# A change to a kernel

A Trainium2 kernel in Tile. Each change is traced through the code before it is run; then its result is given, and at the end why.

## The inputs

From the reference program:

~~~python
kernel_name = 'mk_adaln_ffn_d1_seqx_r2_178a76'
~~~

The reference program's inputs, by name, type and shape:

~~~text
x: float32 [2, 2048, 512]
cond_1024: float32 [2, 512]
L0_cond_weight: float32 [512, 512]
L0_ffn_gate_w: float32 [2, 512]
L0_ffn_w1: float32 [2, 512, 2048]
L0_ffn_b1: float32 [2, 2048]
L0_ffn_w2: float32 [2, 2048, 512]
L0_ffn_b2: float32 [2, 512]
L0_ffn_sw1: float32 [512, 2048]
L0_ffn_sb1: float32 [2048]
L0_ffn_sw2: float32 [2048, 512]
L0_ffn_sb2: float32 [512]
~~~

## The kernel

This version passes the check below. Parts that the changes do not touch are left out, as marked.

~~~python
import math
from contextlib import ExitStack
import concourse.bass as bass
import concourse.tile as tile
from concourse import mybir
from concourse.bass import ts
from concourse._compat import with_exitstack
F32 = mybir.dt.float32
I32 = mybir.dt.int32
AF = mybir.ActivationFunctionType
ALU = mybir.AluOpType
@with_exitstack
def kernel_body(
    ctx: ExitStack,
    tc: tile.TileContext,
    xT: bass.AP,
    x: bass.AP,
    condT: bass.AP,
    cw: bass.AP,
    gate: bass.AP,
    w1: bass.AP,
    w2: bass.AP,
# ... lines 23 to 27 left out
):
    nc = tc.nc
    P = 128
    D, N = xT.shape
    B = condT.shape[2]
    E = gate.shape[0]
    H = sw1.shape[1]
    assert E == 2
    KD = D // P
    K2 = KD // 2
    T = 512
    NT = N // T
    TPB = NT // B
    NB = N // P
    HC = H // P
    H2 = HC // 2
    GC = 4
    NG = H // (GC * P)
    U = 2 * T
    NU = N // U
    NLARGE = NU - 1
    MID = NLARGE * U
    MID2 = MID + T
    SMALL = MID2 + 2 * P
    NSMALL = 3
    L = SMALL + NSMALL * P
    NS = L // P
    SCALE = 1.0 / math.sqrt(D)
    EPS = 1e-8
    TIE = 2.0 ** -25
# ... lines 58 to 60 left out
    const = ctx.enter_context(tc.tile_pool(name="const", bufs=1))
    wpool = ctx.enter_context(tc.tile_pool(name="wpool", bufs=3))
    work = ctx.enter_context(tc.tile_pool(name="work", bufs=1))
    dram = ctx.enter_context(tc.tile_pool(name="dram", bufs=1, space=bass.MemoryType.DRAM))
    psum = ctx.enter_context(tc.tile_pool(name="psum", bufs=4, space=bass.MemoryType.PSUM))
    def bank(tag, name):
        return psum.tile([P, T], F32, tag=tag, name=name)
    def io(name, shape=None):
        return work.tile(shape or [P, D], F32, tag="io", name=name, bufs=4)
    zs_all = work.tile([P, 7, K2, T], F32, tag="zs", name="zs_all")
    B11, T1, T2, T4, B21, B22, B12 = range(7)
    def zslot(i, W=T):
        return zs_all[:, i].rearrange("p k w -> p (k w)")[:, : K2 * W].rearrange("p (k w) -> p k w", k=K2)
    zD = dram.tile([N + P, D], F32, name="zD")
    zTD = [dram.tile([P, KD, U], F32, name=f"zTD{u}") for u in range(NU)]
    accD = dram.tile([N + P, D], F32, name="accD")
    s1S = dram.tile([1, H2, P, 4, K2, P], F32, name="s1S")
    s2S = dram.tile([1, 4, P, H2, D // 2], F32, name="s2S")
    s1E = dram.tile([E, H2, P, 4, K2, P], F32, name="s1E")
    s2E = dram.tile([E, 4, P, H2, D // 2], F32, name="s2E")
    H4 = H2 // 2
    LV = ("A11", "A12", "A22", "S1", "S2", "S3", "S4")
    w2S = dram.tile([1, 7, P, 4, H4, P], F32, name="w2S")
    w2E = dram.tile([E, 7, P, 4, H4, P], F32, name="w2E")
    zeroR = dram.tile([E, D], F32, name="zeroR")
    zeroC = dram.tile([E, P, KD], F32, name="zeroC")
    cond_sb = const.tile([P, KD, B], F32, name="cond_sb")
    nc.sync.dma_start(cond_sb, condT)
    cw_sb = wpool.tile([P, KD, D], F32, tag="w2", name="cw_sb")
    cw_v = cw.rearrange("(k p) o -> p k o", p=P)
    xT_v = xT.rearrange("(k p) n -> p k n", p=P)
    xt = {}
    def load_xT(u):
        xt[u] = work.tile([P, KD, U], F32, tag=f"h{u % 2}", name=f"xt{u}")
        for t in range(2):
            nc.sync.dma_start(xt[u][:, :, ts(t, T)], xT_v[:, :, u * U + t * T : u * U + (t + 1) * T])
    ones = const.tile([P, P], F32, name="ones")
    nc.vector.memset(ones, 1.0)
    xt[0] = work.tile([P, KD, U], F32, tag="h0", name="xt0")
    half = K2 * P
    for k in range(K2):
        nc.sync.dma_start(cw_sb[:, k, :half], cw_v[:, k, :half])
        nc.scalar.dma_start(xt[0][:, k, :T], xT_v[:, k, :T])
    nc.sync.dma_start(cw_sb[:, K2:, :half], cw_v[:, K2:, :half])
    nc.scalar.dma_start(xt[0][:, K2:, :T], xT_v[:, K2:, :T])
    nc.sync.dma_start(cw_sb[:, :, half:], cw_v[:, :, half:])
    nc.scalar.dma_start(xt[0][:, :K2, T:], xT_v[:, :K2, T:U])
    nc.sync.dma_start(xt[0][:, K2:, T:], xT_v[:, K2:, T:U])
    b1_sb = const.tile([P, E + 1, HC], F32, name="b1_sb")
    nc.scalar.dma_start(b1_sb, b1T.rearrange("e p c -> p e c"))
    b2_sb = wpool.tile([P, D], F32, tag="w1", name="b2_sb")
    nc.scalar.dma_start(b2_sb[: E + 1, :], b2)
    load_xT(1)
    gate_sb = wpool.tile([P, E, D], F32, tag="w1", name="gate_sb")
    nc.sync.dma_start(gate_sb, gate.unsqueeze(0).to_broadcast([P, E, D]))
    idle = bank("pa", "idle")
    for _ in range(9):
        nc.tensor.matmul(idle[:, :P], ones, ones, start=True, stop=True)
    ident = const.tile([P, P], F32, name="ident")
    nc.gpsimd.memset(ident, 0.0)
    nc.gpsimd.affine_select(
        out=ident, in_=ident, compare_op=ALU.not_equal, fill=1.0,
        base=0, pattern=[[-1, P]], channel_multiplier=1,
    )
    before = const.tile([P, P], F32, name="before")
    nc.gpsimd.memset(before, 0.0)
    nc.gpsimd.affine_select(
        out=before, in_=before, compare_op=ALU.is_ge, fill=1.0,
        base=0, pattern=[[-1, P]], channel_multiplier=1,
    )
    zero_rows = io("zero_rows")
    nc.vector.memset(zero_rows, 0.0)
    nc.gpsimd.dma_start(zD[N:, :], zero_rows)
    nc.gpsimd.dma_start(accD[N:, :], zero_rows)
    tok_i = const.tile([P, NB], I32, name="tok_i")
    nc.gpsimd.iota(tok_i, pattern=[[P, NB]], base=0, channel_multiplier=1)
    tok_f = const.tile([P, NB], F32, name="tok_f")
    nc.vector.tensor_copy(tok_f, tok_i)
    col_i = const.tile([P, P], I32, name="col_i")
    nc.gpsimd.iota(col_i, pattern=[[1, P]], base=0, channel_multiplier=0)
    col_f = const.tile([P, P], F32, name="col_f")
    nc.vector.tensor_copy(col_f, col_i)
    pad_f = const.tile([P, 1], F32, name="pad_f")
    nc.vector.tensor_scalar(pad_f, tok_f[:, :1], float(N + 1), None, add)
    def sums(o, a11, a12, a21, a22):
        s1, s2, s3, s4 = o
        nc.vector.tensor_add(s1, a21, a22)
        nc.vector.tensor_sub(s2, s1, a11)
        nc.vector.tensor_sub(s3, a11, a21)
        nc.vector.tensor_sub(s4, a12, s2)
    ys = const.tile([P, KD, B], F32, name="ys")
    nc.vector.tensor_scalar_mul(ys, cond_sb, SCALE)
    cws = work.tile([P, B, KD, D], F32, tag="O", name="cws")
    def modulate(b, parts=(slice(0, D),)):
        for part in parts:
            for k in range(KD):
                nc.vector.tensor_scalar_mul(cws[:, b, k, part], cw_sb[:, k, part], ys[:, k, b : b + 1])
    def halves(w):
        return [w[:, j * K2 : (j + 1) * K2, i * K2 * P : (i + 1) * K2 * P] for i in range(2) for j in range(2)]
    def sums0(b, tile):
        sums([tile[:, i] for i in range(4)], *halves(cws[:, b]))
        return tile
    modulate(0, (slice(0, half), slice(half, D)))
    cwS = {0: sums0(0, wpool.tile([P, 4, K2, K2 * P], F32, tag="w2", name="cwS0"))}
    ys2 = const.tile([P, KD, B], F32, name="ys2")
    nc.vector.tensor_mul(ys2, ys, ys)
    cw2 = wpool.tile([P, KD, D], F32, tag="w2", name="cw2")
    dd = const.tile([P, KD, B], F32, name="dd")
    bsum = const.tile([P, KD], F32, name="bsum")
    def modulation_parts():
        for k in range(KD):
            nc.scalar.activation(cw2[:, k, :], cw_sb[:, k, :], AF.Square)
        var = const.tile([P, KD, B], F32, name="var")
        pd = bank("po", "pd")
        for k in range(KD):
            nc.tensor.matmul(pd[:B, :D], ys2[:, k, :], cw2[:, k, :], start=(k == 0), stop=(k == KD - 1))
        vr = work.tile([P, D], F32, tag="zrow", name="vr", bufs=2)
        nc.vector.tensor_scalar_add(vr[:B, :], pd[:B, :D], EPS)
        yield
        pv = bank("po", "pv")
        for o in range(KD):
            nc.tensor.transpose(pv[:, ts(o, B)], vr[:B, ts(o, P)], ident[:B, :B])
        nc.vector.tensor_copy(var.rearrange("p k b -> p (k b)"), pv[:, : KD * B])
        root = const.tile([P, KD, B], F32, name="root")
        nc.scalar.activation(root, var, AF.Sqrt)
        d0 = const.tile([P, KD, B], F32, name="d0")
        nc.vector.reciprocal(d0, root)
        nt = const.tile([P, KD, B], F32, name="nt")
        nc.vector.tensor_mul(nt, d0, d0)
        nc.vector.tensor_mul(nt, nt, var)
        nc.vector.tensor_scalar(nt, nt, -0.5, 1.5, ALU.mult, add)
        nc.vector.tensor_mul(dd, d0, nt)
        yield
        pb = bank("po", "pb")
        for o in range(KD):
            nc.tensor.matmul(
                pb[:, o : o + 1], b2_sb[: E + 1, ts(o, P)], ones[: E + 1, :1], start=True, stop=True
            )
        nc.vector.tensor_copy(bsum, pb[:, :KD])
        yield
    modulation = modulation_parts()
    gdiff = work.tile([P, D], F32, tag="zrow", name="gdiff", bufs=2)
    def job1(e, c):
        r = work.tile([P, KD, 2, P], F32, tag="cr", name="r1", bufs=2)
        for i in range(2):
            nc.gpsimd.dma_start(
                r[:, :, i, :], w1[e][:, ts(c + i * H2, P)].rearrange("(k p) h -> p k h", p=P)
            )
        def make():
            o = work.tile([P, 4, K2, P], F32, tag="zp", name="o1")
            lo, hi = slice(0, K2), slice(K2, KD)
            sums([o[:, i] for i in range(4)], r[:, lo, 0], r[:, hi, 0], r[:, lo, 1], r[:, hi, 1])
            nc.sync.dma_start(s1E[e, c], o)
        return make
    def split_twice(todo):
        def load(src, q, *_):
            r = wpool.tile([P, 4, D], F32, tag="w2", name="jobr")
            nc.gpsimd.dma_start(r, src.rearrange("(j k q p) d -> q p (j k) d", p=P, q=H4, k=2)[q])
            return r
        def group(l0, x, y):
            s2_, s3_, s1_, s4_ = (y[:, l0 : l0 + x(0, 0).shape[1], i] for i in range(4))
            sums((s1_, s2_, s3_, s4_), x(0, 0), x(1, 0), x(0, 1), x(1, 1))
        def keep(dst, q, l0, n, y):
            for i in range(4):
                nc.sync.dma_start(dst[l0 : l0 + n].rearrange("l p m q d -> q m p l d")[q, i], y[:, :, i])
        held = load(*todo[0])
        yield
        a, b = slice(0, D // 2), slice(D // 2, D)
        for i, (src, q, dst, store, then) in enumerate(todo):
            r = held
            S = wpool.tile([P, 4, 2, D // 2], F32, tag="w2", name="jobs")
            sums([S[:, i] for i in range(4)], r[:, 0:2, a], r[:, 2:4, a], r[:, 0:2, b], r[:, 2:4, b])
            for k in range(2):
                nc.sync.dma_start(store.rearrange("s p (k q) d -> q k p s d", q=H4)[q, k], S[:, :, k])
            yield
            for l in (0, 2):
                y = work.tile([P, 2, 4, P], F32, tag="cs", name="y", bufs=2)
                group(0, lambda k, m: S[:, l : l + 2, k, ts(m, P)], y)
                keep(dst, q, 3 + l, 2, y)
            if i + 1 < len(todo):
                held = load(*todo[i + 1])
            yield
            y = S.rearrange("p s k d -> p (s k d)")[:, : 12 * P].rearrange("p (l m d) -> p l m d", l=3, m=4)
            rj = r.rearrange("p (j k) d -> p j k d", k=2)
            group(0, lambda k, m: rj[:, :, k, ts(m, P)], y)
            group(2, lambda k, m: rj[:, 1:2, k, D // 2 + m * P : D // 2 + (m + 1) * P], y)
            keep(dst, q, 0, 3, y)
            if then:
                yield
                then(q, r)
            yield
    part = {}
    rb1 = const.tile([P, E, HC], F32, name="rb1")
    nc.vector.tensor_scalar_max(rb1, b1_sb[:, :E, :], 0.0)
    zero_late = []
    def zeros_add(e, q, r):
        if q == 0:
            part[e] = work.tile([P, D], F32, tag="zrow", name=f"part{e}", bufs=2)
        for i in range(4):
            s = rb1[:, e, i * H4 + q : i * H4 + q + 1]
            if q == 0 and i == 0:
                nc.vector.tensor_scalar_mul(part[e], r[:, i, :], s)
            else:
                nc.vector.scalar_tensor_tensor(part[e], r[:, i, :], s, part[e], ALU.mult, add)
        if q == H4 - 1:
            zero_late.append(lambda: zeros_end(e))
    def zeros_end(e):
        pc = bank("pa", f"pcr{e}")
        nc.tensor.matmul(pc[:1, :D], ones[:, :1], part[e], start=True, stop=True)
        row = io(f"crow{e}")
        nc.vector.tensor_copy(row[:1, :], pc[:1, :D])
        nc.gpsimd.dma_start(zeroR[1 - e].unsqueeze(0), row[:1, :])
        pc = bank("pa", f"pcc{e}")
        for o in range(KD):
            nc.tensor.matmul(pc[:, o : o + 1], part[e][:, ts(o, P)], ones[:, :1], start=True, stop=True)
        col = const.tile([P, KD], F32, name=f"ccol{e}")
        nc.vector.tensor_copy(col, pc[:, :KD])
        nc.gpsimd.dma_start(zeroC[1 - e], col)
    class Jobs:
        def __init__(self, jobs):
            self.jobs, self.make = jobs, None
        def step(self, more=True):
            make, self.make = self.make, (self.jobs.pop(0)() if self.jobs and more else None)
            if make:
                make()
    expert_jobs = Jobs([lambda e=e, c=c: job1(e, c) for e in range(E) for c in range(H2)])
    split_jobs = [(sw2, q, w2S[0], s2S[0], None) for q in range(H4)]
    for e in range(E):
        split_jobs += [
            (w2[e], q, w2E[e], s2E[e], lambda q, r, e=e: zeros_add(e, q, r)) for q in range(H4)
        ]
    def split_hooks(n):
        steps = split_twice([split_jobs.pop(0) for _ in range(n)])
        def step():
            for f in zero_late[:]:
                zero_late.remove(f)
                f()
            next(steps, None)
        hooks = {c: [step] for c in range(H2 - 1)}
        hooks.update({("in", c): [step] for c in range(H2 - 1)})
        return hooks
    score = const.tile([P, NB], F32, name="score")
    mask = const.tile([P, NB], F32, name="mask")
    zt = {}
    def rows_of(u, j, tag="pa"):
        pt = bank(tag, f"pt{u}_{j}")
        for k in range(KD):
            nc.tensor.transpose(pt[:, ts(k, P)], zt[u][:, k, ts(j, P)], ident)
        zr = io(f"zr{u}_{j}")
        nc.scalar.copy(zr, pt)
        junk = work.tile([P, D], F32, tag="zp", name=f"junk{u}_{j}")
        c = u * (U // P) + j
        nc.vector.scalar_tensor_tensor(
            junk, zr, 1.0, gdiff, ALU.mult, ALU.mult, accum_out=score[:, c : c + 1],
        )
        nc.gpsimd.dma_start(zD[ts(c, P), :], zr)
    def z_sums(W=T):
        z = [zslot(i, W) for i in range(7)]
        nc.vector.tensor_sub(z[T1], z[B12], z[B11])
        nc.vector.tensor_sub(z[T2], z[B22], z[T1])
        nc.vector.tensor_sub(z[B12], z[B22], z[B12])
        nc.vector.tensor_sub(z[T4], z[B21], z[T2])
    def load_z(u):
        for slot, k, t in ((B11, 0, 0), (B21, K2, 0), (B22, K2, T), (B12, 0, T)):
            nc.gpsimd.dma_start(zslot(slot), zTD[u][:, k : k + K2, t : t + T])
    lo, hi, t0, t1 = slice(0, K2), slice(K2, KD), slice(0, T), slice(T, U)
    def z_unit(u):
        b = u * U // (N // B)
        x_ = xt[u]
        z_ = zt[u] = work.tile([P, KD, U], F32, tag=f"h{2 + u % 2}", name=f"zt{u}")
        rows = list(range(U // P)) if u > 0 else []
        a11, a12, a21, a22 = halves(cws[:, b])
        s1, s2, s3, s4 = (cwS[b][:, i] for i in range(4))
        x11, x12, x21, x22 = x_[:, lo, t0], x_[:, lo, t1], x_[:, hi, t0], x_[:, hi, t1]
        x1, x2, x4 = (
            work.tile([P, K2, T], F32, tag=tag, name=f"x{i}_{u}", bufs=2)
            for i, tag in ((1, "cr"), (2, "cr"), (4, "cs"))
        )
        def product(tag, j, a, x, ps=None):
            start = ps is None
            if rows:
                rows_of(u - 1, rows.pop(0), "po" if j in (6, 7, 4, 3) else "pa")
            if start:
                ps = [bank(tag, f"z{j}_{u}_{i}") for i in range(K2)]
            for k in range(K2):
                for i in range(K2):
                    nc.tensor.matmul(
                        ps[i], a[:, k, ts(i, P)], x[:, k, :],
                        start=(start and k == 0), stop=(k == K2 - 1), skip_group_check=not start,
                    )
            return ps
        def temps(tag):
            return [work.tile([P, T], F32, tag=tag, name=f"z{tag}{u}_{i}", bufs=2) for i in range(K2)]
        def scaled(o, i, k):
            nc.scalar.mul(o, i, dd[:, k, b : b + 1])
        c1, u2, u3 = temps("s1"), temps("u2"), temps("u3")
        p1 = product("po", 1, a11, x11)
        for i in range(K2):
            nc.scalar.copy(c1[i], p1[i])
        nc.vector.tensor_sub(x1, x12, x11)
        nc.vector.tensor_sub(x2, x22, x1)
        nc.vector.tensor_sub(x12, x22, x12)
        nc.vector.tensor_sub(x4, x21, x2)
        product("po", 2, a12, x21, p1)
        if u == 0:
            next(modulation)
        p6 = product("pa", 6, s2, x2)
        for i in range(K2):
            nc.vector.tensor_add(u2[i], p6[i], c1[i])
        if u == 0:
            next(modulation)
        for i in range(K2):
            scaled(z_[:, i, t0], p1[i], i)
        p7 = product("pa", 7, s3, x12)
        for i in range(K2):
            nc.vector.tensor_add(u3[i], p7[i], u2[i])
        if u == 0:
            next(modulation)
        if u == NU - 1:
            z_sums()
            first[0][1]()
        p5 = product("po", 5, s1, x1)
        for i in range(K2):
            nc.vector.tensor_add(z_[:, K2 + i, t1], p5[i], u3[i])
            scaled(z_[:, K2 + i, t1], z_[:, K2 + i, t1], K2 + i)
        if u == 0:
            modulate(1)
        if u == NU - 1:
            first[1][1]()
        if u == 1:
            cwS[1] = sums0(1, wpool.tile([P, 4, K2, K2 * P], F32, tag="w2", name="cwS1"))
        p4 = product("pa", 4, a22, x4)
        for i in range(K2):
            nc.vector.tensor_add(z_[:, K2 + i, t0], p4[i], u3[i])
            scaled(z_[:, K2 + i, t0], z_[:, K2 + i, t0], K2 + i)
        nc.gpsimd.dma_start(zTD[u][:, :, t0], z_[:, :, t0])
        product("po", 3, s4, x22, p5)
        for i in range(K2):
            nc.vector.tensor_add(z_[:, i, t1], p5[i], u2[i])
            scaled(z_[:, i, t1], z_[:, i, t1], i)
        nc.gpsimd.dma_start(zTD[u][:, :, t1], z_[:, :, t1])
        for j in rows:
            rows_of(u - 1, j)
    def shared_a1(c):
        return sw1[:, ts(c, P)].rearrange("(k p) h -> p k h", p=P)
    def made(c):
        w = wpool.tile([P, 14, P], F32, tag="w1", name=f"w1m_{c}")
        a21 = work.tile([P, K2, P], F32, tag="hs", name=f"a21_{c}", bufs=2)
        nc.sync.dma_start(w[:, 0:4, :], shared_a1(c))
        nc.sync.dma_start(w[:, 4:6, :], shared_a1(c + H2)[:, K2:, :])
        nc.sync.dma_start(a21, shared_a1(c + H2)[:, :K2, :])
        def make():
            sums([w[:, 6 + 2 * i : 8 + 2 * i] for i in range(4)], w[:, 0:2], w[:, 2:4], a21, w[:, 4:6])
            nc.gpsimd.dma_start(s1S[0, c].rearrange("p s k h -> p (s k) h"), w[:, 6:14])
        return w, make
    first = []
    for u in range(NU):
        if u == NU - 1:
            first += [made(c) for c in range(2)]
        z_unit(u)
        if u + 2 < NU:
            load_xT(u + 2)
        if u == 0:
            nc.vector.tensor_sub(gdiff, gate_sb[:, 1, :], gate_sb[:, 0, :])
        if u == 1:
            load_z(0)
    def small(name, shape=None, dtype=F32):
        return const.tile(shape or [P, 1], dtype, name=name)
    def sort_parts():
        nc.vector.tensor_scalar(mask, score, TIE, None, ALU.is_gt)
        yield
        pr = bank("pa", "pr")
        nc.tensor.matmul(pr[:, :NB], before, mask, start=True, stop=True)
        r1 = small("r1", [P, NB])
        nc.vector.tensor_copy(r1, pr[:, :NB])
        pc = bank("pa", "pc")
        nc.tensor.matmul(pc[:, :NB], ones, mask, start=True, stop=True)
        tot = small("tot", [P, NB])
        nc.vector.tensor_copy(tot, pc[:, :NB])
        yield
        run = tot
        s = 1
        while s < NB:
            nxt = small(f"run{s}", [P, NB])
            nc.vector.tensor_copy(nxt[:, :s], run[:, :s])
            nc.vector.tensor_add(nxt[:, s:], run[:, s:], run[:, : NB - s])
# ... lines 447 to 471 left out
        NPC = NLARGE + 2 + NSMALL
# ... lines 473 to 481 left out
        def step(acc, r, at, by, name):
            jump = small(name, [P, NB])
            nc.vector.tensor_scalar(jump, r, at, by, ALU.is_ge, ALU.mult)
            nc.vector.tensor_add(acc, acc, jump)
        def line(name, of, by, plus):
            v = small(name)
            nc.vector.tensor_scalar(v, of, by, plus, ALU.mult, add)
            return v
# ... lines 490 to 494 left out
        by = line("by0", ua, -1.0, float(MID + T))
        nc.vector.tensor_sub(by, by, tb)
        step(pos0, r0, ua, by, "j0")
        at = small("at1")
# ... lines 499 to 503 left out
        at = line("at2", ua, -1.0, float(MID))
# ... lines 505 to 525 left out
        yield
        pi = bank("po", "pi")
        G = 4
        for c0 in range(0, NB + G, G):
# ... lines 530 to 535 left out
            if c0 < NB:
                at_lo = io(f"at_lo{c0}", [P, G, P])
                at_hi = io(f"at_hi{c0}", [P, G, NS])
                for i in range(G):
                    c = c0 + i
# ... lines 541 to 556 left out
    def begin_late(n):
        for i in range(min(n, len(late))):
            if not isinstance(late[i], list):
                late[i] = [late[i]()]
    def run_late(n, ahead=2):
        begin_late(n)
        for _ in range(min(n, len(late))):
            late.pop(0)[0]()
        begin_late(ahead)
    def unit(name, W, src, bias, row, hooks, after):
        V = 2 * W
        def half_bank(tag, name):
            return bank(tag, name)[:, :W]
        weights, a2, d2, ws, split = src
        h11, h22, h21, h12 = (
            work.tile([P, H2, W], F32, tag=f"h{i}", name=f"h{i}{name}") for i in range(4)
        )
        Q = W // 2
        def quarter(x):
            return x.rearrange("p k w -> p (k w)").rearrange("p (c q) -> p c q", q=Q)
        places = [quarter(zslot(i, W)) for i in range(7)]
        class Operand:
            def __init__(self, x, at):
                left, right = slice(0, Q), slice(Q, W)
                b11, b12, b21, b22 = x[:, :H4, left], x[:, :H4, right], x[:, H4:, left], x[:, H4:, right]
                t1, t2, t4 = (places[i] for i in at[:3])
                t3 = places[at[3]] if len(at) > 3 else b12
                self.of = {"a11": b11, "S1": t1, "S2": t2, "S3": t3, "a22": t4, "a12": b21, "S4": b22}
                self.sums = [
                    lambda: nc.vector.tensor_sub(t1, b12, b11),
                    lambda: nc.vector.tensor_sub(t2, b22, t1),
                    lambda: nc.vector.tensor_sub(t3, b22, b12),
                    lambda: nc.vector.tensor_sub(t4, b21, t2),
                ]
        if split is not None:
            x1 = Operand(h11, (0, 1, 2, 3))
        last = None
        ws = list(ws) + [weights(c) for c in range(len(ws), 2)]
        for c in range(H2):
# ... lines 596 to 602 left out
            def product(ps, wi, zi, start, stop, w=w):
                for k in range(K2):
                    nc.tensor.matmul(
                        ps, w[:, wi + k, :], zslot(zi, W)[:, k, :],
                        start=(start and k == 0), stop=(stop and k == K2 - 1),
                        skip_group_check=not start,
                    )
            def temp(tag):
                return work.tile([P, W], F32, tag=tag, name=f"{tag}{name}_{c}", bufs=2)
            def relu(o, i, half, c=c):
                hc = c + half * H2
                nc.scalar.activation(o, i, AF.Relu, bias=bias[:, hc : hc + 1], scale=1.0)
            s1, u2, u3 = temp("s1"), temp("u2"), temp("u3")
            p1 = half_bank("pa", f"p1{name}_{c}")
            product(p1, 0, B11, True, True)
            nc.scalar.copy(s1, p1)
            if last is not None:
                last()
            p6 = half_bank("pa", f"p6{name}_{c}")
            product(p6, 8, T2, True, True)
            nc.vector.tensor_add(u2, p6, s1)
            product(p1, 2, B21, False, True)
            relu(h11[:, c, :], p1, 0)
            for f in hooks.get(("in", c), ()):
                f()
            p7 = half_bank("pa", f"p7{name}_{c}")
            product(p7, 10, B12, True, True)
            nc.vector.tensor_add(u3, p7, u2)
            p5 = half_bank("po", f"p5{name}_{c}")
            product(p5, 6, T1, True, True)
            nc.vector.tensor_add(h22[:, c, :], p5, u3)
            relu(h22[:, c, :], h22[:, c, :], 1)
            p4 = half_bank("pa", f"p4{name}_{c}")
            product(p4, 4, T4, True, True)
            nc.vector.tensor_add(h21[:, c, :], p4, u3)
            relu(h21[:, c, :], h21[:, c, :], 1)
            def last(c=c, p5=p5, u2=u2, product=product, relu=relu):
                product(p5, 12, B22, False, True)
                nc.vector.tensor_add(h12[:, c, :], p5, u2)
                relu(h12[:, c, :], h12[:, c, :], 0)
            if c > 0:
# ... lines 644 to 646 left out
        if split is not None:
            for f in x1.sums:
                f()
        last()
        run_late(len(late))
        o_t = work.tile([P, KD, V], F32, tag="O", name=f"o{name}")
        lo, hi, t0, t1 = slice(0, K2), slice(K2, KD), slice(0, W), slice(W, V)
        o11, o12, o21, o22 = o_t[:, lo, t0], o_t[:, lo, t1], o_t[:, hi, t0], o_t[:, hi, t1]
        def at(name):
            for f in hooks.get(name, ()):
                f()
        left, right = slice(0, D // 2), slice(D // 2, D)
        def layer2_once():
            def product(tag, j, wsrc, h, ps=None):
                w = wpool.tile([P, H2, D // 2], F32, tag="w2", name=f"w2{name}_{j}")
                nc.sync.dma_start(w, wsrc)
                start = ps is None
                if start:
                    ps = [half_bank(tag, f"q{j}{name}_{i}") for i in range(K2)]
                for c in range(H2):
                    for i in range(K2):
                        nc.tensor.matmul(
                            ps[i], w[:, c, ts(i, P)], h[:, c, :],
                            start=(start and c == 0), stop=(c == H2 - 1), skip_group_check=not start,
                        )
                return ps
            def block_sums(o, x0, x1):
                for c in range(0, H2, 2):
                    nc.vector.tensor_sub(o[:, c : c + 2, :], x0[:, c : c + 2, :], x1[:, c : c + 2, :])
            def tt(o, ps, v):
                for i in range(K2):
                    nc.vector.tensor_add(o[:, i], ps[i], v[:, i])
            def stt(o, ps, b, v):
                for i in range(K2):
                    nc.vector.scalar_tensor_tensor(o[:, i], ps[i], b[:, i : i + 1], v[:, i], add, add)
            q1 = product("po", 1, a2(0)[:, :, left], h11)
            for i in range(K2):
                nc.scalar.copy(o22[:, i], q1[i])
            at("m0")
            block_sums(h11, h12, h11)
            q3 = product("pa", 3, d2(3), h22)
            for i in range(K2):
                nc.scalar.copy(o12[:, i], q3[i])
            product("po", 2, a2(1)[:, :, left], h21, q1)
            for i in range(K2):
                nc.scalar.activation(o11[:, i], q1[i], AF.Identity, bias=row[:, i : i + 1], scale=1.0)
            block_sums(h12, h22, h12)
            at("m1")
            block_sums(h22, h22, h11)
            q7 = product("pa", 7, d2(2), h12)
            block_sums(h21, h21, h22)
            q6 = product("po", 6, d2(1), h22)
            at("m2")
            tt(o21, q6, o22)
            nc.vector.tensor_add(o12, o12, o21)
            tt(o21, q7, o21)
            q5 = product("po", 5, d2(0), h11)
            at("m3")
            stt(o22, q5, row[:, K2:], o21)
            stt(o12, q5, row[:, :K2], o12)
            q4 = product("pa", 4, a2(1)[:, :, right], h21)
            at("m4")
            stt(o21, q4, row[:, K2:], o21)
        def parts(l):
            if l[0] == "S":
                blocks = d2(int(l[1]) - 1)
            else:
                blocks = a2(int(l[2]) - 1)[:, :, right if l == "A22" else left]
            return blocks, split(LV.index(l))
        def layer2_twice():
            c1, c2 = (work.tile([P, K2, W], F32, tag="cr", name=f"c{i}{name}", bufs=2) for i in range(2))
            places.append(quarter(c1))
            def difference(o, x0, x1):
                return [
                    lambda c=c: nc.vector.tensor_sub(o[:, c : c + 2, :], x0[:, c : c + 2, :], x1[:, c : c + 2, :])
                    for c in range(0, H2, 2)
                ]
            x3, x2 = Operand(h22, (4, 5, 6, 7)), Operand(h21, (0, 1, 2, 3))
            x5, x7 = Operand(h11, (4, 5, 6, 7)), Operand(h12, (1, 2, 3))
            x6, x4 = Operand(h22, (4, 5, 6)), Operand(h21, (1, 2, 3))
            def plus(o, x, b=None):
                if b is None:
                    return [lambda: nc.vector.tensor_add(o, o, x)]
                return [
                    lambda i=i: nc.vector.scalar_tensor_tensor(
                        o[:, i], o[:, i], b[:, i : i + 1], x[:, i], add, add
                    )
                    for i in range(K2)
                ]
            def seven(step, l, x, o, fill):
                blocks, sums_of = parts(l)
                w = {}
                t = wpool.tile([P, 4, H4, P], F32, tag="w2", name=f"w2{name}_{step}_0")
                nc.sync.dma_start(t[:, 0], blocks[:, :H4, :P])
                nc.sync.dma_start(t[:, 1:], sums_of[:, :3])
                w.update({m: t[:, i] for i, m in enumerate(("a11", "S2", "S3", "S1"))})
                t = wpool.tile([P, 3 * H4 * P], F32, tag="w2", name=f"w2{name}_{step}_1")
                both = t[:, : 2 * H4 * P].rearrange("p (c d) -> p c d", d=2 * P)
                nc.sync.dma_start(both, blocks[:, H4:, :])
                w["a12"], w["a22"] = both[:, :, :P], both[:, :, P:]
                w["S4"] = t[:, 2 * H4 * P :].rearrange("p (c d) -> p c d", d=P)
                nc.sync.dma_start(w["S4"], sums_of[:, 3])
                o11, o12, o21, o22 = (o[:, i, j * Q : (j + 1) * Q] for i in range(2) for j in range(2))
                fill, n = list(fill), 0
                def product(m, tag=None, ps=None):
                    start = ps is None
                    if start:
                        ps = bank(tag, f"{m}{name}_{step}")[:, :Q]
                    for c in range(H4):
                        nc.tensor.matmul(
                            ps, w[m][:, c, :], x.of[m][:, c, :],
                            start=(start and c == 0), stop=(c == H4 - 1), skip_group_check=not start,
                        )
                    return ps
                def more():
                    nonlocal n
                    n += 1
                    upto = -(-len(fill) * n // 7)
                    for f in fill[len(done) : upto]:
                        f()
                        done.append(f)
                    at(("n", step, n))
                def temp(tag):
                    return work.tile([P, Q], F32, tag=tag, name=f"{tag}{name}_{step}", bufs=2)
                done = []
                s1, u2, u3 = temp("s1"), temp("u2"), temp("s1")
                p1 = product("a11", "po")
                nc.scalar.copy(s1, p1)
                more()
                p5 = product("S1", "po")
                more()
                p6 = product("S2", "pa")
                nc.vector.tensor_add(u2, p6, s1)
                more()
                p7 = product("S3", "pa")
                nc.vector.tensor_add(u3, p7, u2)
                nc.vector.tensor_add(o22, p5, u3)
                more()
                p4 = product("a22", "pa")
                nc.vector.tensor_add(o21, p4, u3)
                more()
                product("a12", ps=p1)
                nc.scalar.copy(o11, p1)
                more()
                product("S4", ps=p5)
                nc.vector.tensor_add(o12, p5, u2)
                more()
            at("m0")
            rlo, rhi = row[:, :K2], row[:, K2:]
            seven(1, "A11", x1, o21, x3.sums)
            seven(3, "S4", x3, o12, difference(h11, h12, h11) + x2.sums)
            seven(2, "A12", x2, o11, difference(h12, h22, h12) + x5.sums)
            seven(5, "S1", x5, o22, difference(h22, h22, h11) + x7.sums)
            at("m2")
            seven(7, "S3", x7, c1, difference(h21, h21, h22) + x6.sums)
            seven(6, "S2", x6, c2, x4.sums + plus(o12, o22) + plus(o22, c1) + plus(o11, o21, rlo))
            at("m3")
            seven(4, "A22", x4, c2, plus(o21, c2) + plus(o12, o21, rlo)
                  + plus(o22, o21, rhi) + plus(o21, c1))
            at("m4")
            for f in plus(o21, c2, rhi):
                f()
        if split is None:
            layer2_once()
        else:
            layer2_twice()
        def put(j):
            then = after(j)
            def rest():
                pt = bank("pa", f"po{name}_{j}")
                for k in range(KD):
                    nc.tensor.transpose(pt[:, ts(k, P)], o_t[:, k, ts(j, P)], ident)
                then(pt)
            return rest
# ... lines 821 to 823 left out
    def piece(name, zt, n, load, bias, hooks, after):
        po = [bank("po", f"po{name}_{j}") for j in range(n // P)]
        prev = None
        def layer2(wt, h, g, thens=None):
            for j in range(n // P):
                for c in range(GC):
                    nc.tensor.matmul(
                        po[j], h[:, c, ts(j, P)], wt[:, c, :],
                        start=(g == 0 and c == 0), stop=(g == NG - 1 and c == GC - 1),
                    )
                if thens:
                    thens[j](po[j])
        for g in range(NG):
            wa, wb = load(g)
            h = work.tile([P, GC, T], F32, tag=f"h{g % 2}", name=f"h{name}_{g}")
            for c in range(GC):
                ph = bank("pa", f"ph{name}_{g}_{c}")
                for k in range(KD):
                    nc.tensor.matmul(
# ... lines 843 to 857 left out
    def hosted(name, zt, load, bias, after):
        W = 2 * P
        po = []
        ws = [load(0, W)]
        def step(c):
# ... lines 863 to 865 left out
            if c == 0:
                po.append(bank("po", f"po{name}"))
            h = work.tile([P, 2, P], F32, tag="hs", name=f"h{name}_{c}", bufs=2)
            ph = bank("pa", f"ph{name}_{c}")
            for i in range(2):
                for k in range(KD):
# ... lines 872 to 880 left out
            def second():
                for i in range(2):
                    at = KD * W + i * D
                    nc.tensor.matmul(
                        po[0], h[:, i, :], w[:, at : at + D],
                        start=(c == 0 and i == 0), stop=(c == H2 - 1 and i == 1),
                    )
                if c == H2 - 1:
                    after(0)(po[0])
            box[name] = second
        hooks = {("in", c): [lambda c=c: step(c)] for c in range(H2)}
        hooks.update({c: [lambda: box.pop(name)()] for c in range(H2)})
        return hooks
    def shared_after(u):
        def after(j):
            c = u * (U // P) + j
            xr = io(f"xr{c}")
            nc.gpsimd.dma_start(xr, x[ts(c, P), :])
            def then(pt):
                nc.vector.tensor_add(xr, pt, xr)
                nc.gpsimd.dma_start(accD[ts(c, P), :], xr)
            return then
        return after
    def stored(a1, d1, name):
        def weights(c):
            w = wpool.tile([P, 14, P], F32, tag="w1", name=f"w1{name}_{c}")
            nc.sync.dma_start(w[:, 0:4, :], a1(c))
            nc.sync.dma_start(w[:, 4:6, :], a1(c + H2)[:, K2:, :])
            nc.sync.dma_start(w[:, 6:14, :], d1(c))
            return w, lambda: None
        return weights
    def shared_weights(u):
        return made if u == 0 else stored(
            shared_a1, lambda c: s1S[0, c].rearrange("p s k h -> p (s k) h"), f"s{u}"
        )
    def shared_src(u, ws):
        return (
            shared_weights(u),
            lambda i: sw2.rearrange("(i c p) d -> i p c d", p=P, i=2)[i],
            lambda s: s2S[0, s],
            ws,
            lambda l: w2S[0, l],
        )
    pieces = [(k * U, U) for k in range(NLARGE)] + [(MID, T), (MID2, 2 * P)]
    pieces += [(SMALL + j * P, P) for j in range(NSMALL)]
    def begin(k):
# ... lines 927 to 930 left out
        b1p = work.tile([P, HC], F32, tag="b1p", name=f"b1p{k}", bufs=3)
        nc.sync.dma_start(b1p, b1T[bass.ds(ev, 1), :, :].rearrange("e p c -> p (e c)"))
        if pieces[k][1] >= T:
            zero = work.tile([P, KD], F32, tag="zc", name=f"zc{k}", bufs=2)
            nc.sync.dma_start(zero, zeroC[bass.ds(ev, 1)].rearrange("e p k -> p (e k)"))
        else:
            zero = work.tile([P, D], F32, tag="zrow", name=f"zrow{k}", bufs=2)
            nc.sync.dma_start(zero, zeroR[bass.ds(ev, 1), :].to_broadcast([P, D]))
        return ev, b1p, zero
    def gather(r, c):
        nc.gpsimd.indirect_dma_start(
            out=r, out_offset=None, in_=zD[:, :],
            in_offset=bass.IndirectOffsetOnAxis(ap=box["idx"][:, c : c + 1], axis=0),
        )
    def turn(name, rows, to):
        for q in range(KD):
            pt = bank("pa", f"pst{name}_{q}")
            for j, r in enumerate(rows):
                nc.tensor.transpose(pt[:, ts(j, P)], r[:, ts(q, P)], ident)
            nc.scalar.copy(to(q), pt[:, : len(rows) * P])
    def prepare_unit(k):
        s0, n = pieces[k]
        W = n // 2
        slots = {(0, 0): B11, (1, 0): B21, (1, 1): B22, (0, 1): B12}
        def m0():
            rows = []
            for i in range(2):
                t = work.tile([P, 2, D], F32, tag="cs", name=f"rows{k}_{i}", bufs=2)
                rows += [t[:, 0], t[:, 1]]
            rows += [work.tile([P, D], F32, tag="u3", name=f"row{k}_{i}", bufs=2) for i in range(2)]
            rows += [io(f"zr{k}_{j}") for j in range(2)]
            rows = rows[: n // P]
            for j, r in enumerate(rows):
                gather(r, s0 // P + j)
            box["rows"] = rows
        def half(t):
            rows = box["rows"][t * (W // P) : (t + 1) * (W // P)]
            turn(f"{k}_{t}", rows, lambda q: zslot(slots[q // K2, t], W)[:, q % K2, :])
        return {
            "m0": [m0, lambda: box.update(b=begin(k))],
            ("n", 4, 1): [lambda: half(0)],
            ("n", 4, 3): [lambda: half(1)],
            ("n", 4, 6): [lambda: z_sums(W)],
        }
    def prepare_rows(k, key, tile_of, at0, at1):
        s0, n = pieces[k]
        def first():
            zt = tile_of()
            rows = [io(f"zr{k}_{j}") for j in range(n // P)]
            for j, r in enumerate(rows):
                gather(r, s0 // P + j)
            box[key] = zt, rows, begin(k)
        def second():
            zt, rows, _ = box[key]
            turn(f"{k}", rows, lambda q: zt[:, q, :n])
        return {at0: [first], at1: [second]}
    def zp_tile():
        return work.tile([P, KD, 2 * P], F32, tag="zp", name="zp")
    def merge(*ds):
        out = {}
        for d in ds:
            for k, v in d.items():
                out.setdefault(k, []).extend(v)
        return out
    def routed_after(k, zero=None):
        def after(j):
            c = pieces[k][0] // P + j
            at = bass.IndirectOffsetOnAxis(ap=box["idx"][:, c : c + 1], axis=0)
            ar = io(f"ar{c}")
            nc.gpsimd.indirect_dma_start(out=ar, out_offset=None, in_=accD[:, :], in_offset=at)
            if zero is not None:
                nc.vector.tensor_add(ar, ar, zero)
            def then(pt):
                nc.vector.tensor_add(ar, pt, ar)
                nc.gpsimd.indirect_dma_start(out=out[:, :], out_offset=at, in_=ar, in_offset=None)
            return then
        return after
    LARGE, HALF, SMALLS = NLARGE, NLARGE + 1, NLARGE + 2
    def sort_step():
        next(sort, None)
    def routed_weights(k, ev):
        one = one_of(ev)
        return stored(
            lambda c: w1[one, :, ts(c, P)].rearrange("e (k p) h -> p (e k) h", p=P),
            lambda c: s1E[one, c].rearrange("e p s k h -> p (e s k) h"),
            f"r{k}",
        )
    def one_of(ev):
        return bass.ds(ev, 1)
    def first_weights(get):
        def do():
            weights = get()
            box["ws"] = [weights(c) for c in range(3)]
        return {"m2": [do]}
    def next_routed(k):
        return merge(prepare_unit(k), first_weights(lambda: routed_weights(k, box["b"][0])))
    def next_small(k, at0=("n", 3, 1), at1=("n", 4, 5)):
        return prepare_rows(k, "zp", zp_tile, at0, at1)
# ... lines 1029 to 1050 left out
    def hosted_small(k):
        zp, _, (ev, b1s, zrow) = box["zp"]
        own = one_of(ev)
        def load(c, W):
            w = wpool.tile([P, KD * W + 2 * D], F32, tag="w2", name=f"ws{k}_{c}")
            nc.sync.dma_start(
                w[:, : KD * W].rearrange("p (k h) -> p k h", k=KD),
                w1[own, :, ts(c, W)].rearrange("e (k p) h -> p (e k) h", p=P),
            )
            nc.sync.dma_start(
                w[:, KD * W :].rearrange("p (c d) -> p c d", c=2),
                w2[own, ts(c, W), :].rearrange("e (c p) d -> p (e c) d", p=P),
            )
            return w
# ... lines 1065 to 1087 left out
    def load(g):
        at = 2 * (g % 3)
        a = zs_all[:, at : at + 2].rearrange("p s k w -> p (s k w)").rearrange("p (k h) -> p k h", k=KD)
        nc.sync.dma_start(a, w1[one, :, ts(g, GC * P)].rearrange("e (k p) h -> p (e k) h", p=P))
        c = wpool.tile([P, GC, D], F32, tag="w2", name=f"w2l_{g}")
        nc.sync.dma_start(c, w2[one, ts(g, GC * P), :].rearrange("e (c p) d -> p (e c) d", p=P))
        return a, c
    piece("l", zt, n, load, b1p, {}, routed_after(HALF, zrow))
    run_late(len(late))
def kernel(x, cond_1024, L0_cond_weight, L0_ffn_gate_w, L0_ffn_w1, L0_ffn_b1,
# ... lines 1098 to 1102 left out
    B, S, D = a["x"].shape
    P = 128
    KD = D // P
    E, H = a["L0_ffn_b1"].shape
    def rows_to_partitions(m):
        return m.reshape(m.shape[0], -1, P).transpose(2, 1, 0)
# ... lines 1109 to 1125 left out
    for name, v in ins:
        v = np.ascontiguousarray(v)
        arrays[name] = v
        args.append(nc.dram_tensor(name, v.shape, mybir.dt.from_np(v.dtype), kind="ExternalInput").ap())
    args.append(nc.dram_tensor("out", (B * S + P, D), F32, kind="ExternalOutput").ap())
# ... lines 1131 to 1136 left out
~~~

## The check

Each version is built for the chip and then run in the instruction-level simulator with its race detector on. The run must end, and the outputs must be finite and agree with the reference within bounds. A version can fail by a data race, a semaphore race, a deadlock, NaN or inf, wrong values, a read of memory that it has not written, or a refusal by the build. The simulator fills memory that was never written with NaN and refuses most reads of bytes that still belong to an earlier tile. Tile gives a tile its slot at its first write; tiles of one tag take their slots in the order in which the code first writes them, while other ready work may be reordered; a deadlock over slots is found when the kernel is built.

## Change 1, to the kernel above

~~~diff
--- before.py
+++ after.py
@@ -102,10 +102,10 @@
         nc.sync.dma_start(cw_sb[:, k, :half], cw_v[:, k, :half])
         nc.scalar.dma_start(xt[0][:, k, :T], xT_v[:, k, :T])
     nc.sync.dma_start(cw_sb[:, K2:, :half], cw_v[:, K2:, :half])
-    nc.scalar.dma_start(xt[0][:, K2:, :T], xT_v[:, K2:, :T])
-    nc.sync.dma_start(cw_sb[:, :, half:], cw_v[:, :, half:])
-    nc.scalar.dma_start(xt[0][:, :K2, T:], xT_v[:, :K2, T:U])
-    nc.sync.dma_start(xt[0][:, K2:, T:], xT_v[:, K2:, T:U])
+    nc.gpsimd.dma_start(xt[0][:, K2:, :T], xT_v[:, K2:, :T])
+    nc.scalar.dma_start(cw_sb[:, :, half:], cw_v[:, :, half:])
+    nc.sync.dma_start(xt[0][:, :K2, T:], xT_v[:, :K2, T:U])
+    nc.scalar.dma_start(xt[0][:, K2:, T:], xT_v[:, K2:, T:U])
     b1_sb = const.tile([P, E + 1, HC], F32, name="b1_sb")
     nc.scalar.dma_start(b1_sb, b1T.rearrange("e p c -> p e c"))
     b2_sb = wpool.tile([P, D], F32, tag="w1", name="b2_sb")
@@ -128,10 +128,6 @@
         out=before, in_=before, compare_op=ALU.is_ge, fill=1.0,
         base=0, pattern=[[-1, P]], channel_multiplier=1,
     )
-    zero_rows = io("zero_rows")
-    nc.vector.memset(zero_rows, 0.0)
-    nc.gpsimd.dma_start(zD[N:, :], zero_rows)
-    nc.gpsimd.dma_start(accD[N:, :], zero_rows)
     tok_i = const.tile([P, NB], I32, name="tok_i")
     nc.gpsimd.iota(tok_i, pattern=[[P, NB]], base=0, channel_multiplier=1)
     tok_f = const.tile([P, NB], F32, name="tok_f")
@@ -150,6 +146,8 @@
         nc.vector.tensor_sub(s4, a12, s2)
     ys = const.tile([P, KD, B], F32, name="ys")
     nc.vector.tensor_scalar_mul(ys, cond_sb, SCALE)
+    ys2 = const.tile([P, KD, B], F32, name="ys2")
+    nc.vector.tensor_mul(ys2, ys, ys)
     cws = work.tile([P, B, KD, D], F32, tag="O", name="cws")
     def modulate(b, parts=(slice(0, D),)):
         for part in parts:
@@ -160,10 +158,8 @@
     def sums0(b, tile):
         sums([tile[:, i] for i in range(4)], *halves(cws[:, b]))
         return tile
-    modulate(0, (slice(0, half), slice(half, D)))
-    cwS = {0: sums0(0, wpool.tile([P, 4, K2, K2 * P], F32, tag="w2", name="cwS0"))}
-    ys2 = const.tile([P, KD, B], F32, name="ys2")
-    nc.vector.tensor_mul(ys2, ys, ys)
+    modulate(0, (slice(0, half),))
+    cwS = {0: wpool.tile([P, 4, K2, K2 * P], F32, tag="w2", name="cwS0")}
     cw2 = wpool.tile([P, KD, D], F32, tag="w2", name="cw2")
     dd = const.tile([P, KD, B], F32, name="dd")
     bsum = const.tile([P, KD], F32, name="bsum")
@@ -171,13 +167,13 @@
         for k in range(KD):
             nc.scalar.activation(cw2[:, k, :], cw_sb[:, k, :], AF.Square)
         var = const.tile([P, KD, B], F32, name="var")
-        pd = bank("po", "pd")
+        pd = bank("pa", "pd")
         for k in range(KD):
             nc.tensor.matmul(pd[:B, :D], ys2[:, k, :], cw2[:, k, :], start=(k == 0), stop=(k == KD - 1))
         vr = work.tile([P, D], F32, tag="zrow", name="vr", bufs=2)
         nc.vector.tensor_scalar_add(vr[:B, :], pd[:B, :D], EPS)
         yield
-        pv = bank("po", "pv")
+        pv = bank("pa", "pv")
         for o in range(KD):
             nc.tensor.transpose(pv[:, ts(o, B)], vr[:B, ts(o, P)], ident[:B, :B])
         nc.vector.tensor_copy(var.rearrange("p k b -> p (k b)"), pv[:, : KD * B])
@@ -191,7 +187,7 @@
         nc.vector.tensor_scalar(nt, nt, -0.5, 1.5, ALU.mult, add)
         nc.vector.tensor_mul(dd, d0, nt)
         yield
-        pb = bank("po", "pb")
+        pb = bank("pa", "pb")
         for o in range(KD):
             nc.tensor.matmul(
                 pb[:, o : o + 1], b2_sb[: E + 1, ts(o, P)], ones[: E + 1, :1], start=True, stop=True
@@ -251,7 +247,6 @@
             yield
     part = {}
     rb1 = const.tile([P, E, HC], F32, name="rb1")
-    nc.vector.tensor_scalar_max(rb1, b1_sb[:, :E, :], 0.0)
     zero_late = []
     def zeros_add(e, q, r):
         if q == 0:
@@ -357,20 +352,39 @@
         p1 = product("po", 1, a11, x11)
         for i in range(K2):
             nc.scalar.copy(c1[i], p1[i])
-        nc.vector.tensor_sub(x1, x12, x11)
-        nc.vector.tensor_sub(x2, x22, x1)
-        nc.vector.tensor_sub(x12, x22, x12)
-        nc.vector.tensor_sub(x4, x21, x2)
+        sub_ = nc.vector.tensor_sub
+        if u == 0:
+            sub_(x1, x12, x11)
+            modulate(0, (slice(half, D),))
+            nc.vector.tensor_add(s1, a21, a22)
+            sub_(s2, s1, a11)
+            sub_(s3, a11, a21)
+            sub_(x2, x22, x1)
+            sub_(x12, x22, x12)
+            sub_(s4, a12, s2)
+            sub_(x4, x21, x2)
+        else:
+            sub_(x1, x12, x11)
+            sub_(x2, x22, x1)
+            sub_(x12, x22, x12)
+            sub_(x4, x21, x2)
         product("po", 2, a12, x21, p1)
+        def rest1():
+            for i in range(K2):
+                scaled(z_[:, i, t0], p1[i], i)
+        def rest5(p5):
+            for i in range(K2):
+                nc.vector.tensor_add(z_[:, K2 + i, t1], p5[i], u3[i])
+                scaled(z_[:, K2 + i, t1], z_[:, K2 + i, t1], K2 + i)
         if u == 0:
+            p5 = product("po", 5, s1, x1)
             next(modulation)
         p6 = product("pa", 6, s2, x2)
         for i in range(K2):
             nc.vector.tensor_add(u2[i], p6[i], c1[i])
         if u == 0:
             next(modulation)
-        for i in range(K2):
-            scaled(z_[:, i, t0], p1[i], i)
+        rest1()
         p7 = product("pa", 7, s3, x12)
         for i in range(K2):
             nc.vector.tensor_add(u3[i], p7[i], u2[i])
@@ -379,10 +393,9 @@
         if u == NU - 1:
             z_sums()
             first[0][1]()
-        p5 = product("po", 5, s1, x1)
-        for i in range(K2):
-            nc.vector.tensor_add(z_[:, K2 + i, t1], p5[i], u3[i])
-            scaled(z_[:, K2 + i, t1], z_[:, K2 + i, t1], K2 + i)
+        if u > 0:
+            p5 = product("po", 5, s1, x1)
+        rest5(p5)
         if u == 0:
             modulate(1)
         if u == NU - 1:
@@ -422,6 +435,11 @@
             load_xT(u + 2)
         if u == 0:
             nc.vector.tensor_sub(gdiff, gate_sb[:, 1, :], gate_sb[:, 0, :])
+            nc.vector.tensor_scalar_max(rb1, b1_sb[:, :E, :], 0.0)
+            zero_rows = io("zero_rows")
+            nc.vector.memset(zero_rows, 0.0)
+            nc.gpsimd.dma_start(zD[N:, :], zero_rows)
+            nc.gpsimd.dma_start(accD[N:, :], zero_rows)
         if u == 1:
             load_z(0)
     def small(name, shape=None, dtype=F32):
~~~

### Trace

1. The diff, hunk by hunk.
- Loads: four start-up DMAs into `xt[0]` and `cw_sb` change queue (sync, scalar, gpsimd).
- `zero_rows` (tag "io", writing `zD[N:]` and `accD[N:]`) moves to after `z_unit(0)`.
- `ys2` moves up to just after `ys`.
- `modulate(0, ...)` keeps only the first half. `cwS[0]` becomes an unwritten "w2" tile, filled later.
- `pd`, `pv` and `pb` move from PSUM tag "po" to "pa".
- `rb1`'s `tensor_scalar_max` moves to after `z_unit(0)`.
- In `z_unit`, unit 0 interleaves the second-half modulation and the four weight sums with the x sums. Product 5 of unit 0 moves ahead of product 6. `rest1` and `rest5` wrap old code.

2. Loads. Is every byte still loaded? `xt[0]` gets `[:, k, :T]` for k below K2, then `[:, K2:, :T]` on gpsimd, `[:, :K2, T:]` on sync and `[:, K2:, T:]` on scalar: four disjoint quarters that cover the tile. `cw_sb` gets the first half per k, then K2 onward, then `[:, :, half:]` on scalar. Sources match destinations in shape. Both sides are F32, so there is no cast; the Trainium skill's DMA page allows a plain copy from any of these three issuers. That page also says that queue order gives no completion order, so nothing may rely on queue placement. Here the consumers are tile accesses, and Tile builds waits from the tile history: the reader `x12 - x11` waits for each overlapping DMA. Coverage is complete.

3. `zero_rows`. Tag "io" has 4 slots. In unit 0, `rows = ... if u > 0 else []`, so `rows_of` makes no `zr`, and no printed call uses "io" between the old and the new place. It is therefore still the first "io" tile; the next is `zr0_0` in unit 1. It is memset before its two DMAs. Rows N onward are read only by the late gathers through `zD[:, :]` and `accD[:, :]`, traced after this write. `rows_of` writes other rows. Nothing reads them early.

4. `ys2 = ys * ys` follows the write of `ys` at once; its first reader is the `pd` matmul. `rb1` is allocated before `zeros_add` as before, and its write comes after `z_unit(0)`. `zeros_add` runs only from the split hooks, which belong to the later units. `b1_sb` is a const tile with its own slot. The write precedes the read.

5. Halves. `halves(w)` walks i (output half), then j (k half). So `a11` and `a12` lie in columns `0:half`, and `a21` and `a22` in `half:D`. Product 1 reads `a11`, written by the first `modulate(0, (slice(0, half),))` over all k. Product 2 reads `a12`, the same columns. `s1 = a21 + a22` comes after `modulate(0, (slice(half, D),))`. Does `half` inside `z_unit` mean the right thing? `z_unit` has no local of that name, so it takes `half = K2 * P` of the body; the other `half` names are a parameter of `relu` and a function inside `prepare_unit`. It does.

6. Do the sums keep their values? Old order: s1, s2 = s1-a11, s3 = a11-a21, s4 = a12-s2. The new lines are the same four, with s2 before s4. For x: x1 = x12-x11, x2 = x22-x1, then `sub_(x12, x22, x12)` in place, then x4 = x21-x2. The in-place overwrite comes after the only other read of the old x12, in x1. Order and operands match. The inputs of product 5 are `s1` and `x1`, both written above it; those of 6 are `s2` and `x2`; of 7 `s3` and the new `x12`; of 4 `a22` and `x4`; of 3 `s4` and `x22`. Each is written earlier. Units 1 onward take the else branch, the old four lines.

7. Tag "w2", 3 slots. Could delaying the first write of `cwS0` change the slot order? First writes now run: `cw_sb` (DMA), `cwS0` (at `tensor_add(s1, a21, a22)`), then `cw2` (Square, in the first `next(modulation)`, later in the code). That is the same order and three slots. The fourth tile, `cwS1`, comes in unit 1 and takes `cw2`'s slot; its last readers, the `pd` matmuls, are traced in unit 0, and none of them waits on `cwS1`. No cycle.

8. `dd`. `rest1` scales by `dd[:, k, b : b + 1]`. Unit 0 traces: product 5, first `next` (pd, vr), product 6, u2, second `next` (pv, var, root, dd), `rest1()`. `dd` is written before it is read. The third `next` (pb) comes after product 7 and u3 as before. `u3` is written before `rest5(p5)` in every unit.

9. PSUM "po" in unit 0, 4 banks: K2 = 2 fits the tile of one bank per half (`pt` holds KD blocks of 128 in 512 columns, so KD = 4 at D = 512). `p1` takes 2 and `p5` takes 2, which is exactly 4. Is another "po" bank wanted while both are held? `pd`, `pv` and `pb` are now "pa", and unit 0 has no `rows_of`. So none until `p1` of unit 1, which takes the banks freed by `rest1`. `rest1` depends on `dd`, which depends only on "pa" banks. In unit 1 the `rows_of` of product 6 takes a bank of unit 0's `p5`, freed after product 3's readers.

10. PSUM "pa" in unit 0, 4 banks, in order: idle, pd, p6_0, p6_1, pv, p7_0, p7_1, pb, p4_0, p4_1. The first four fill the tag. `pv` needs one freed: idle ends after its nine matmuls, and nothing reads it. `p7_0` and `p7_1` take pd's bank (freed by the `vr` add) and p6's (freed by u2, which needs `c1`, copied before product 2). `pb` needs another of p6 or pv, freed by the u2 adds or by the `var` copy. `p4` takes the banks of pv and p7, freed by the var and u3 reads. Each release depends only on earlier code. No slot cycle.

11. Accumulation. The PSUM page of the Trainium skill says that a `first_mm` clears bits over its whole bank in the written quadrants, so an open group is at risk from another start in its own bank. `p1` and `p5` are open together, in four separate banks; `pd`, `pv` and `pb` are live tiles in other banks. Product 2 adds onto `p1` after the `c1` copies. Product 3 adds onto `p5` after `rest5` has read it, a WAR that Tile tracks, and neither bank is restarted between. For u > 0, `if u > 0: p5 = product("po", 5, ...)` sits at the old place, so `rows.pop` order is unchanged. `p5` is bound on both paths.

12. Sizes and operands. No tile is new or larger, so space stays. Vector ops read SBUF, with at most one PSUM input. gpsimd touches only SBUF and DRAM. Left out: 58-60 and the later parts; no changed name is decided there by what is printed.

13. Weighing. No fault came out. The riskiest new access is holding `p5` open in "po" across the modulation matmuls; `pd = bank("pa", "pd")` and its two companions close it, since "po" then carries exactly four banks. The late `cwS0` write is next, closed by its place ahead of the `cw2` Squares. The forecast is a pass.

Verdict before the run: it passes the check (chance of passing: 92 in 100).

### Result

The version passed the check. It also gave the right result on a Trainium2 chip.

## Why change 1 passed

A near version deadlocked:

~~~text
DeadlockException: Deadlock detected!
Tile xt2_276 (needed by I-277, InstDMACopy from kernel.py::96) is waiting for a slot of tag 'h0' of pool 'work' (bufs=1); all of that tag's slots are held by xt0_91.
Tile pd_202 (needed by I-203, InstMatmult from kernel.py::172) is waiting for a slot of tag 'po' of pool 'psum' (bufs=4); all of that tag's slots are held by z1_0_0_167, z1_0_1_168, z5_0_0_191, z5_0_1_192.
If the tiles on a line above must be live at the same time, raise bufs= for their tag or give some of them another tag.
  line 1149, in kernel: with tile.TileContext(nc) as tc:
~~~

From that version to this one:

~~~diff
--- before.py
+++ after.py
@@ -168,5 +168,5 @@
             nc.scalar.activation(cw2[:, k, :], cw_sb[:, k, :], AF.Square)
         var = const.tile([P, KD, B], F32, name="var")
-        pd = bank("po", "pd")
+        pd = bank("pa", "pd")
         for k in range(KD):
             nc.tensor.matmul(pd[:B, :D], ys2[:, k, :], cw2[:, k, :], start=(k == 0), stop=(k == KD - 1))
@@ -174,5 +174,5 @@
         nc.vector.tensor_scalar_add(vr[:B, :], pd[:B, :D], EPS)
         yield
-        pv = bank("po", "pv")
+        pv = bank("pa", "pv")
         for o in range(KD):
             nc.tensor.transpose(pv[:, ts(o, B)], vr[:B, ts(o, P)], ident[:B, :B])
@@ -188,5 +188,5 @@
         nc.vector.tensor_mul(dd, d0, nt)
         yield
-        pb = bank("po", "pb")
+        pb = bank("pa", "pb")
         for o in range(KD):
             nc.tensor.matmul(
~~~

The tightest place is PSUM tag "po" in unit 0. Its pool has `bufs=4`. Product 1 opens two banks, and moving `p5 = product("po", 5, s1, x1)` above `next(modulation)` opens two more, so all four are held when the modulation matmuls start.

`p1` is released only after `rest1()`, which scales by `dd`. `dd` comes from `var`, which comes from `vr`, which reads `pd`. `p5` is released only after product 3 and its readers, and `rest5` needs `u3`, traced later still. A `pd` or `pv` bank taken from "po" would therefore wait on `p1`, whose release waits on it, or on `p5`, whose release needs products 7 and 3, which come behind the `pd` and `pv` instructions on TensorE. `pb` is not on the `dd` chain and is traced after `rest1()`.

`pd = bank("pa", "pd")` keeps this open: "pa" then holds only the idle bank. `pv = bank("pa", "pv")` does the same for the next link of the `dd` chain.

The near version has "po" on these lines. Its message says `pd_202` waits for tag 'po', with all slots held by `z1_0_0_167`, `z1_0_1_168`, `z5_0_0_191` and `z5_0_1_192`. The line about `xt2_276` waiting for 'h0' is likely a consequence: later products of unit 0 that read `xt0` are stuck behind `pd`. The message gives the slot rule; the code gives the release chain. The build stops there, so the near version has no program for a chip.

The trace in hindsight. Step 9 decided it: "which is exactly 4" for `p1` and `p5`, with `rest1` depending on `dd` through "pa" alone. The near version's four named holders confirm that count and the two tiles per product. 

Step 9's "KD = 4 at D = 512" is true, though the bank it cites only bounds KD: `nc.sync.dma_start(w[:, 0:4, :], shared_a1(c))` fixes KD at 4, and two z1 and two z5 tiles in the message agree with K2 = 2. Step 4's place for the split hooks partly rests on left-out lines.

The pass settles for this version the doubts over the late `cwS0` write, the "pa" order of step 10 and the moved `zero_rows`; the right result on the chip is a separate run that agrees. A version with only `pd` or only `pv` moved to "pa" was not run.

To carry over. When a product that keeps its PSUM banks open is moved ahead of other work, count the slots of its tag at that point, and, if the early holders fill them all, check that no tile their release depends on asks for the same tag.
